# A change to a kernel

A Trainium2 kernel in raw Bass. Each change is traced through the code before it is run; then its result is given, and at the end why.

## The inputs

From the reference program:

~~~python
kernel_name = 'mk_flamingo_gated_d2_seqx_r8_4d34d0'
~~~

The reference program's inputs, by name, type and shape:

~~~text
x: float32 [32, 128, 128]
ctx_1024: float32 [32, 77, 128]
mask_BxS2_bf1: bool [32, 77]
g_xattn: float32 [2]
g_ffn: float32 [2]
L0_xattn_W_q: float32 [16, 128, 8]
L0_xattn_W_k: float32 [16, 128, 8]
L0_xattn_W_v: float32 [16, 128, 8]
L0_xattn_W_o: float32 [128, 128]
L0_xattn_b_o: float32 [128]
L0_ffn_w1: float32 [512, 128]
L0_ffn_conv_w: float32 [512, 1, 3]
L0_ffn_conv_b: float32 [512]
L0_ffn_w2: float32 [128, 512]
L1_xattn_g_x: float32 [128]
L1_xattn_b_x: float32 [128]
L1_xattn_g_l: float32 [128]
L1_xattn_b_l: float32 [128]
L1_xattn_Wq: float32 [128, 1024]
L1_xattn_Wkv: float32 [128, 2048]
L1_xattn_Wout: float32 [1024, 128]
L1_xattn_g_o: float32 [128]
L1_xattn_b_o: float32 [128]
L1_ffn_Wg: float32 [8, 128]
L1_ffn_W1: float32 [8, 256, 128]
L1_ffn_W2: float32 [8, 256, 128]
L1_ffn_W3: float32 [8, 128, 256]
~~~

## The kernel

This version passes the check below. Parts that the changes do not touch are left out, as marked.

~~~python
import concourse.bass as bass
from concourse import mybir
from contextlib import ExitStack
FP32 = mybir.dt.float32
FP16 = mybir.dt.float16
INT32 = mybir.dt.int32
UINT32 = mybir.dt.uint32
UINT8 = mybir.dt.uint8
ALU = mybir.AluOpType
ACT = mybir.ActivationFunctionType
AX = mybir.AxisListType
B, S, D = 32, 128, 128
# ... lines 13 to 21 left out
E, MH = 8, 2
T = 256
ROW = 2 * 128 + 16
TILES = (2 * B * S + E * (T - 1)) // T
ROWS = E * B * S + (TILES - 2 * B * S // T) * T
# ... lines 27 to 51 left out
        last = dve.bn_stats(bn[:, b], w.X[:, b])
    link(last)
    for b in range(B):
        last = dve.bn_aggr(w.mv[:, b], bn[:, b])
    link(last)
def linker(eng, sem, base=0):
    n = [0]
    def link(ins):
        n[0] += 1
        ins.then_inc(sem, 1)
        eng.wait_ge(sem, base + n[0])
    return link
class Memory:
# ... lines 65 to 70 left out
    def sb(self, name, shape, dt=FP32):
        return self.stack.enter_context(self.nc.sbuf_tensor(f"{self.tag}_{name}", shape, dt))
    def sem(self, name):
        if self.spent is None:
            return self.stack.enter_context(self.nc.semaphore(f"{self.tag}_{name}"))
        self.spent.append(self.nc.alloc_semaphore(f"{self.tag}_{name}"))
        return self.spent[-1]
    def block(self):
        return self.stack.enter_context(self.nc.Block())
def setup(nc, a, w, bank):
    with Memory(nc, "setup", w.spent) as m:
# ... lines 82 to 87 left out
        nat_moe = m.sb("nat_moe", [128, 2, E * MH, D])
        nat_w3 = m.sb("nat_w3", [128, E * MH, D])
        nat_g = m.sb("nat_g", [E, 1, D])
# ... lines 91 to 102 left out
        iota_i = m.sb("iota_i", [128, E], INT32)
        row_i, is_low = m.sb("row_i", [128, 1], INT32), m.sb("is_low", [128, 2], INT32)
        rows_in, blank_in, tile_i = m.sem("rows_in"), m.sem("blank_in"), m.sb("tile_i", [1, TILES], INT32)
        x_in = [m.sem(f"x_in{i}") for i in range(4)]
        ctx_in, l0_in, ffn_in, l1_in, moe_in, small_in = (
            m.sem(n) for n in ("ctx_in", "l0_in", "ffn_in", "l1_in", "moe_in", "small_in"))
        made, tanh_done, summed, quant_done, chain, tiles_done, hi_done, lo_done, plain_hi, mask_done, pchain = (
            m.sem(n) for n in ("made", "tanh_done", "summed", "quant_done", "chain", "tiles_done", "hi_done",
                               "lo_done", "plain_hi", "mask_done", "pchain"))
# ... lines 112 to 135 left out
        def lows(k):
            return sum(lo is not None for _, _, _, lo, _ in tiles[:k])
# ... lines 138 to 146 left out
        def _(sp):
# ... lines 148 to 159 left out
            sp.dma_start(w.tokens.rearrange("(t p) r -> p t r", p=128),
                         w.blank[:].unsqueeze(1).broadcast_to([128, ROWS // 128, ROW])).then_inc(w.cleared, 16)
        @block.scalar
        def _(act):
            act.dma_start(gates[:, 0:2], a["gx"].rearrange("(o n) -> o n", o=1).broadcast_to([128, 2])).then_inc(small_in, 16)
            act.dma_start(gates[:, 2:4], a["gf"].rearrange("(o n) -> o n", o=1).broadcast_to([128, 2])).then_inc(small_in, 16)
# ... lines 166 to 175 left out
            act.dma_start(mask_rows[:], a["mask"].rearrange("(o b) c -> o (b c)", o=1).broadcast_to([128, B * C])).then_inc(small_in, 16)
            for i, src in enumerate((a["bo0"], a["go1"], a["bo1"])):
                act.dma_start(rows[:, i], src.rearrange("(o n) -> o n", o=1).broadcast_to([128, D])).then_inc(small_in, 16)
# ... lines 179 to 238 left out
        def _(pool):
            link = linker(pool, pchain)
            link(pool.memset(w.ident[:], 0.0))
            link(pool.memset(w.identh[:], 0.0))
            pool.affine_select(out=w.ident[:], in_=w.ident[:], compare_op=ALU.not_equal, fill=1.0, base=0,
                               pattern=[[-1, 128]], channel_multiplier=1).then_inc(made, 1)
            pool.memset(ones[:], 1.0).then_inc(made, 1)
            pool.affine_select(out=w.identh[:], in_=w.identh[:], compare_op=ALU.not_equal, fill=1.0, base=0,
                               pattern=[[-1, 128]], channel_multiplier=1).then_inc(made, 1)
            pool.iota(row_i[:], pattern=[[0, 1]], base=0, channel_multiplier=1).then_inc(rows_in, 1)
            link(pool.iota(iota_i[:], pattern=[[1, E]], base=0, channel_multiplier=0))
            link(pool.tensor_copy(w.iota[:], iota_i[:]))
# ... lines 251 to 253 left out
            link(pool.affine_select(out=w.lower[:], in_=w.lower[:], compare_op=ALU.is_ge, fill=0.0, base=-1,
                                    pattern=[[1, 128]], channel_multiplier=-1))
            pool.memset(w.ones_h[:], 1.0)
            pool.tensor_scalar(w.region[:], w.iota[:], float(B * S), None, ALU.mult)
            link(pool.memset(w.upper_e[:], 1.0))
            link(pool.affine_select(out=w.upper_e[:], in_=w.upper_e[:], compare_op=ALU.is_ge, fill=0.0, base=0,
                                    pattern=[[1, E], [-1, E]], channel_multiplier=0))
            link(pool.iota(tile_i[:], pattern=[[1, TILES]], base=0, channel_multiplier=0))
# ... lines 262 to 267 left out
        def _(dve):
# ... lines 269 to 307 left out
            dve.wait_ge(rows_in, 1)
# ... lines 309 to 317 left out
            for n, dst in enumerate((w.q0h, w.q0l, w.k0h, w.k0l)):
                heads = comp[:, n].rearrange("p (j i d) -> p i j d", j=G, d=DK0)
                for i in range(HG):
                    dve.tensor_copy(dst[:, i], heads[:, i].unsqueeze(2).broadcast_to([128, G, PARTS, DK0]))
            for k, (src, _, hi, lo, scale) in enumerate(tiles):
# ... lines 323 to 328 left out
                if lo is not None:
# ... lines 330 to 339 left out
def split_transposed(nc, w, bank, tag, jobs, before=None, after=None):
    with Memory(nc, tag, w.spent) as m:
        for at, job in enumerate(jobs):
# ... lines 343 to 345 left out
            job.ready, job.turned, job.high, job.split = (m.sem(f"{x}_{n}") for x in ("ready", "turned", "high", "split"))
            job.banks = [bank[2 * at + u][:, 0:CH * rows].rearrange("p (c r) -> p c r", r=rows) for u in range(2)]
        chain = m.sem("chain")
        pre, post = (work(m) if work is not None else None for work in (before, after))
# ... lines 350 to 369 left out
        def _(dve):
            if pre is not None:
# ... lines 372 to 375 left out
            if post is not None:
# ... lines 377 to 391 left out
        def _(act):
            for job in jobs:
                def copy(k, u):
# ... lines 395 to 397 left out
                    for dst in (job.whole[:, u], job.hi(chunk)):
                        if job.gain is None:
# ... lines 400 to 419 left out
def project0(nc, w, bank, xh, xl, ch, cl, qst, kst, vals):
    with Memory(nc, "project0") as m:
        q_high, k_high = m.sb("q_high", [128, 2, CH, S], FP16), m.sb("k_high", [128, 2, CH, C], FP16)
        q_done, q_hi, q_lo, k_done, k_hi, k_lo, v_done, v_hi, v_out, biased = (
            m.sem(n) for n in ("q_done", "q_hi", "q_lo", "k_done", "k_hi", "k_lo", "v_done", "v_hi", "v_out", "biased"))
# ... lines 425 to 498 left out
        def _(pool):
            for k in range(NCH):
                rows = w.X[:, CH * k:CH * k + CH, :]
                pool.tensor_tensor(rows, rows, w.bias0[:].unsqueeze(1).broadcast_to([S, CH, D]), ALU.add).then_inc(biased, 1)
def attention0(nc, w, bank, qst, kst, vals):
    with Memory(nc, "attention0") as m:
# ... lines 505 to 514 left out
        (scored, maxed, shifted, exped, p_split, mixed, totalled, inverted, normed, heads_hi, heads_lo, projected, added,
         bn_done) = (
            m.sem(n) for n in ("scored", "maxed", "shifted", "exped", "p_split", "mixed", "totalled", "inverted", "normed",
                               "heads_hi", "heads_lo", "projected", "added", "bn_done"))
        turned_in = [m.sem(f"turned_in{u}") for u in range(2)]
# ... lines 520 to 537 left out
        def _(sp):
            for b in range(B):
# ... lines 540 to 542 left out
                sp.dma_start_transpose(turned_h[:, b % 2].unsqueeze(1), heads_h[:, b % 2]).then_inc(turned_in[b % 2], 16)
                sp.wait_ge(heads_lo, b + 1)
                sp.dma_start_transpose(turned_l[:, b % 2].unsqueeze(1), heads_l[:, b % 2]).then_inc(turned_in[b % 2], 16)
        @block.tensor
        def _(pe):
# ... lines 548 to 556 left out
            def scores_by_key(pair):
# ... lines 558 to 564 left out
                for n in units(pair):
                    for i in range(HG):
                        last = pe.matmul(score_t[n % 4][:, i], negmax[:, n % G, i:i + 1].broadcast_to([S, C]), w.identh[:],
# ... lines 568 to 623 left out
        def _(dve):
# ... lines 625 to 627 left out
            def normalise(b):
# ... lines 629 to 631 left out
                dve.reciprocal(recip[:], summed[:, :, DK0]).then_inc(inverted, 1)
                dve.wait_ge(inverted, b + 1)
                dve.tensor_tensor(heads_out[:, b % 2], summed[:, :, 0:DK0], recip[:].unsqueeze(2).broadcast_to([S, H, DK0]),
# ... lines 635 to 674 left out
def feed_forward0(nc, w, bank):
    with Memory(nc, "feed_forward0") as m:
# ... lines 677 to 685 left out
        (rsqrt_done, normed_in, scales, rounded_in, quant, turned, rows_hi, rows_lo, conved, activated, silued, returned,
         scale_in, biased_in, whole_in, projected, added, chain, achain, out_scale_in) = (
            m.sem(n) for n in ("rsqrt_done", "normed_in", "scales", "rounded_in", "quant", "turned", "rows_hi", "rows_lo",
                               "conved", "activated", "silued", "returned", "scale_in", "biased_in",
                               "whole_in", "projected", "added", "chain", "achain", "out_scale_in"))
        turned_in = [m.sem(f"turned_in{c}") for c in range(CH)]
# ... lines 692 to 840 left out
        def _(dve):
# ... lines 842 to 877 left out
            def residual(n, c):
# ... lines 879 to 881 left out
                dve.scalar_tensor_tensor(row, out_p.unsqueeze(1), out_of[:, c:c + 1], row, ALU.mult, ALU.add).then_inc(added, 1)
# ... lines 883 to 915 left out
def mask_keys(w, kv, jobs):
    def memory(m):
        diff = m.sb("diff", [D, 2, B // 2, C], FP16)
        steps = m.sem("steps")
        def work(dve, link):
# ... lines 921 to 923 left out
            latent0 = [kv[:, x, 0, 0:1].broadcast_to([D, B // 2, C]) for x in halves]
# ... lines 925 to 947 left out
        return work
    return memory
def context_scale(w):
    def memory(m):
        t1, t2, bn, mv = m.sb("t1", [C, B]), m.sb("t2", [C, B]), m.sb("bn", [C, B, 6]), m.sb("mv", [C, B, 2])
        def work(dve, link):
            for b in range(B):
                last = dve.bn_stats(bn[:, b], w.ctx[0:C, b])
            link(last)
            for b in range(B):
                last = dve.bn_aggr(mv[:, b], bn[:, b])
            link(last)
            rsqrt(dve, link, w.rstd_c[:], mv[:, :, 1], t1[:], t2[:])
            dve.scalar_tensor_tensor(w.shift_c[:], mv[:, :, 0], -1.0, w.rstd_c[:], ALU.mult, ALU.mult)
        return work
    return memory
class Programs:
    def __init__(self, gpsimd, sync, tensor, scalar, vector):
        self.gpsimd, self.sync, self.tensor, self.scalar, self.vector = gpsimd, sync, tensor, scalar, vector
def attention1(m, w, bank, kv):
    HI, LO, MAX = 0, 1, 2
    BATCH = 4
    th, tl = m.sb("th", [D, G, HG, S], FP16), m.sb("tl", [D, G, HG, S], FP16)
    negmax = m.sb("negmax", [S, G, HG], FP16)
    probs_l, probs_c = m.sb("probs_l", [S, 2, HG, S]), m.sb("probs_c", [C, 2, HG, S])
    ph_l, ph_c = m.sb("ph_l", [S, 2, HG, S], FP16), m.sb("ph_c", [C, 2, HG, S], FP16)
    pl_l, pl_c = m.sb("pl_l", [S, 2, HG, S], FP16), m.sb("pl_c", [C, 2, HG, S], FP16)
    vh_l, vh_c = m.sb("vh_l", [S, 2, H, DK1 + 1], FP16), m.sb("vh_c", [C, 2, H, DK1 + 1], FP16)
    vl_l, vl_c = m.sb("vl_l", [S, 2, H, DK1 + 1], FP16), m.sb("vl_c", [C, 2, H, DK1 + 1], FP16)
    recip = m.sb("recip", [S, HG])
    heads_out = w.ctx[:, 16:32].rearrange("p (u t) d -> p u (t d)", u=2).rearrange("p u (h k) -> p u h k", k=DK1)
    heads_h, heads_l = m.sb("heads_h", [S, 2, 2, DK1 * H // 2], FP16), m.sb("heads_l", [S, 2, 2, DK1 * H // 2], FP16)
    turned_h, turned_l = m.sb("turned_h", [D, 2, H // 2, S], FP16), m.sb("turned_l", [D, 2, H // 2, S], FP16)
    out, zn, normed_x = w.ctx[:, 0:2 * BATCH], w.ctx[:, 2 * BATCH:3 * BATCH], w.ctx[:, 3 * BATCH:4 * BATCH]
    bn, mv, bn_x = m.sb("bn", [S, BATCH, 6]), m.sb("mv", [S, BATCH, 2]), m.sb("bn_x", [S, BATCH, 6])
    rstd, shift, part, power = m.sb("rstd", [S, 2, BATCH]), m.sb("shift", [S, 2, BATCH]), m.sb("part", [S, BATCH]), m.sb("power", [S, BATCH])
# ... lines 984 to 990 stand in the diff
    place, slot = m.sb("place", [S, 2, BATCH]), m.sb("slot", [S, 2, 2, BATCH], UINT32)
# ... lines 992 to 1000 stand in the diff
    doubled = w.doubled
    turned_x = [m.sem(f"turned_x{u}") for u in range(2)]
    (ones_in, t_done, t_hi, t_lo, scored, maxed, shifted, exped_l, exped_c, p_split, v_done, v_hi, v_out, mixed, normed, heads_hi,
     heads_lo, projected, out_copied, out_read, out_normed, scaled, summed, x_read, biased, nchain, chain) = (
        m.sem(n) for n in ("ones_in", "t_done", "t_hi", "t_lo", "scored", "maxed", "shifted", "exped_l", "exped_c",
                           "p_split", "v_done", "v_hi", "v_out", "mixed", "normed", "heads_hi", "heads_lo", "projected",
                           "out_copied", "out_read", "out_normed", "scaled", "summed", "x_read", "biased", "nchain", "chain"))
    turned_in = [m.sem(f"turned_in{u}") for u in range(2)]
    t_bank = bank[0][:, :].rearrange("p (h s) -> p h s", s=S)
    score = [bank[1 + i][:, 0:2 * KV].rearrange("p (h k) -> p h k", k=KV) for i in range(2)]
    by_key_l = bank[3][:, :].rearrange("p (h s) -> p h s", s=S)
    by_key_c = bank[4][0:C, :].rearrange("p (h s) -> p h s", s=S)
    mix = bank[5][:, 0:HG * (DK1 + 1)].rearrange("p (h k) -> p h k", k=DK1 + 1)
    VW = HG * DK1
    v_l, v_c = bank[6][:, 0:VW], bank[6][0:C, VW:2 * VW]
    out_p = bank[7][:, 0:D]
    gates = bank[7][:, 128:128 + E * BATCH]
    rank = bank[7][:, 256:256 + E * BATCH].rearrange("p (c e) -> p c e", e=E)
    count = bank[7][:, 384:384 + E]
    LAT, CTX = slice(0, S), slice(S, KV)
    VALUES_AHEAD = 3
    UNITS = B * G
    BATCHES = B // BATCH
    ROUTED = 14
    def unit(n):
        return (n // G, n % G, n // G % 2)
    def ending(b, lag):
        k, rest = divmod(b - lag, BATCH)
        return k if rest == 0 and 0 <= k < BATCHES else None
    def sequences(body):
        for b in range(B + ROUTED):
            body(b)
    def batch(k):
        return slice(BATCH * k, BATCH * k + BATCH)
    def gpsimd(pool):
        def probs_low(b, g):
# ... lines 1037 to 1042 left out
        def add_bias(k):
            rows = w.X[:, batch(k), :]
            pool.tensor_tensor(rows, rows, w.bias1[:].unsqueeze(1).broadcast_to([S, BATCH, D]), ALU.add).then_inc(biased, 1)
        def gain(k):
            pool.wait_ge(out_normed, k + 1)
            pool.tensor_tensor(zn[:], zn[:], w.gain1[:].unsqueeze(1).broadcast_to([S, BATCH, D]), ALU.mult).then_inc(scaled, 1)
        def residual(k):
            rows = w.X[:, batch(k), :]
            pool.wait_ge(scaled, k + 1)
            pool.wait_ge(biased, k + 1)
            pool.tensor_tensor(rows, zn[:], rows, ALU.add).then_inc(summed, 1)
        def heads_low(t, half):
            whole = heads_out[:, t % 2, 8 * half:8 * half + 8].rearrange("p h k -> p (h k)")
            pool.wait_ge(heads_hi, 2 * t + half + 1)
            if t >= 2:
                pool.wait_ge(turned_in[t % 2], 64 * (t // 2))
            pool.tensor_tensor(heads_l[:, t % 2, half], whole, heads_h[:, t % 2, half], ALU.subtract).then_inc(heads_lo, 1)
        link = linker(pool, pchain)
        def row_scale(i, var, mean, eps):
            y, z = rstd[:, i], shift[:, i]
            link(pool.tensor_scalar(part[:], var, eps, None, ALU.add))
            link(pool.tensor_tensor(y, part[:], power[:], ALU.pow))
            for _ in range(1):
                link(pool.tensor_tensor(z, y, y, ALU.mult))
                link(pool.tensor_tensor(z, z, part[:], ALU.mult))
                link(pool.tensor_scalar(z, z, -0.5, 1.5, ALU.mult, ALU.add))
                link(pool.tensor_tensor(y, y, z, ALU.mult))
            link(pool.tensor_scalar(z, mean, -1.0, None, ALU.mult))
            return pool.tensor_tensor(z, z, y, ALU.mult)
        def out_scale(k):
            pool.wait_ge(chain, k + 1)
            row_scale(0, mv[:, :, 1], mv[:, :, 0], EPS * WS * WS).then_inc(out_scaled, 1)
        def x_scale(k):
            pool.wait_ge(xchain, k + 1)
            row_scale(1, w.mv[:, batch(k), 1], w.mv[:, batch(k), 0], EPS).then_inc(x_scaled, 1)
        def fill(k):
            u = k % 2
            pool.wait_ge(pay_hi, k + 1)
            pool.iota(pay[:, u].bitcast(INT32)[:, :, :, D:D + 1].rearrange("p i c o -> p i (c o)"),
                      pattern=[[1, 2], [2 * S, BATCH]], base=2 * S * BATCH * k, channel_multiplier=2).then_inc(numbered, 1)
            pool.tensor_tensor(pay[:, u, 0, :, D:2 * D], normed_x, pay[:, u, 0, :, 0:D], ALU.subtract).then_inc(pay_lo, 1)
        def differ(k):
            pool.wait_ge(topped, 2 * k + 2)
            if k:
# ... lines 1087 to 1100 stand in the diff
            pool.tensor_tensor(at_it[:], is_it[:], spot[:].unsqueeze(1).broadcast_to([S, 2, BATCH, E]), ALU.mult).then_inc(multiplied, 1)
        def count_up(k):
            pool.wait_ge(tallied, k + 1)
            pool.wait_ge(ranked, k + 1)
            if k == 0:
                pool.tensor_copy(so_far[:], tally[:]).then_inc(counted_up, 1)
            else:
                pool.wait_ge(counted_up, k)
                pool.tensor_tensor(so_far[:], so_far[:], tally[:], ALU.add).then_inc(counted_up, 1)
        def send(k, q):
            u, i, c = k % 2, q // BATCH, q % BATCH
            if q == 0:
                if k == 0:
                    pool.wait_ge(w.cleared, 16)
                    pool.wait_ge(padded, 1)
                pool.wait_ge(placed, k + 1)
                if k >= 2:
                    pool.wait_ge(sent[u], 16 * 2 * BATCH * (k // 2))
                link(pool.tensor_copy(slot[:, u], place[:]))
                pool.wait_ge(numbered, k + 1)
                pool.wait_ge(pay_lo, k + 1)
            if i == 1 and c == 0:
                pool.wait_ge(doubled[u], 16 * (k // 2 + 1))
            pool.indirect_dma_start(w.tokens, bass.IndirectOffsetOnAxis(ap=slot[:, u, i, c:c + 1], axis=0),
                                    pay[:, u, i, c], None).then_inc(sent[u], 16)
        def body(b):
            for g in range(G):
                if b < B:
                    probs_low(b, g)
                if g == 1 and 1 <= b <= B:
# ... lines 1131 to 1155 stand in the diff
                    multiply(k)
                if k is not None and g == 1:
                    count_up(k)
                for q in range(2 * BATCH):
# ... lines 1160 to 1165 stand in the diff
    def sync(sp):
        def heads(t, half):
            sp.wait_ge(heads_hi, 2 * t + half + 1)
            sp.dma_start_transpose(turned_h[:, t % 2, 4 * half:4 * half + 4, :],
                                   heads_h[:, t % 2, half]).then_inc(turned_in[t % 2], 16)
            sp.wait_ge(heads_lo, 2 * t + half + 1)
            sp.dma_start_transpose(turned_l[:, t % 2, 4 * half:4 * half + 4, :],
                                   heads_l[:, t % 2, half]).then_inc(turned_in[t % 2], 16)
        def rows(k):
            u = k % 2
            if k >= 2:
                sp.wait_ge(gated, k - 1)
            sp.wait_ge(pay_lo, k + 1)
            for c in range(BATCH):
                sp.dma_start_transpose(rows_t[:, u, c], pay[:, u, 0, c, 0:2 * D]).then_inc(turned_x[u], 16)
            if k >= 2:
                sp.wait_ge(sent[u], 16 * 2 * BATCH * (k // 2))
            sp.dma_start(pay[:, u, 1, :, 0:2 * D], pay[:, u, 0, :, 0:2 * D]).then_inc(doubled[u], 16)
        def body(t):
            if t < B:
                if t >= 2:
                    sp.wait_ge(projected, t - 1)
                for half in range(2):
                    heads(t, half)
            k = ending(t, 7)
            if k is not None:
                rows(k)
        sequences(body)
    def tensor(pe):
        def three(dst, pairs):
            for i, (x, y) in enumerate(pairs):
                last = pe.matmul(dst, x, y, start=i == 0, stop=i == 2)
            return last
        def make_t(b, g, u):
            if late(b * G + g):
                pe.wait_ge(t_lo, b * G + g)
# ... lines 1202 to 1211 left out
            last.then_inc(scored, 1)
        def scores_by_key(b, g, u):
            pe.wait_ge(t_lo, b * G + (g + 1))
            pe.wait_ge(maxed, b * G + (g + 1))
            for dst, part, width, exped in ((by_key_l, LAT, S, exped_l), (by_key_c, CTX, C, exped_c)):
                if late(b * G + g):
                    pe.wait_ge(exped, b * G + g)
                kh, kl = kv[:, b, HI, part], kv[:, b, LO, part]
                pe.matmul(dst, kh, th[:, g], start=True, stop=False)
                pe.matmul(dst, kl, th[:, g], start=False, stop=False)
                pe.matmul(dst, kh, tl[:, g], start=False, stop=False)
                for h in range(HG):
                    last = pe.matmul(dst[:, h], negmax[:, g, h:h + 1].broadcast_to([S, width]), w.identh[:],
                                     start=False, stop=h == HG - 1)
                last.then_inc(shifted, 1)
        def mix_values(b, g, u):
            pe.wait_ge(p_split, b * G + (g + 1))
            pe.wait_ge(v_out, b * G + (g + 1))
            if late(b * G + g):
                pe.wait_ge(normed, b * G + g)
            for h in range(HG):
                v = HG * g + h
                products = [(ph_l[:, g % 2, h], vh_l[:, u, v]), (ph_l[:, g % 2, h], vl_l[:, u, v]), (pl_l[:, g % 2, h], vh_l[:, u, v]),
                            (ph_c[:, g % 2, h], vh_c[:, u, v]), (ph_c[:, g % 2, h], vl_c[:, u, v]), (pl_c[:, g % 2, h], vh_c[:, u, v])]
                for i, (x, y) in enumerate(products):
                    last = pe.matmul(mix[:, h], x, y, start=i == 0, stop=i == len(products) - 1)
            last.then_inc(mixed, 1)
        def values(b, g, u):
            if late(b * G + g):
                pe.wait_ge(v_out, b * G + g)
            cols = slice(VW * g, VW * g + VW)
            for dst, part in ((v_l, LAT), (v_c, CTX)):
                kh, kl = kv[:, b, HI, part], kv[:, b, LO, part]
                last = three(dst, ((kh, w.v1h[:, cols]), (kh, w.v1l[:, cols]), (kl, w.v1h[:, cols])))
            last.then_inc(v_done, 1)
        def project(t):
            pe.wait_ge(turned_in[t % 2], 64 * (t // 2 + 1))
            if late(t):
                pe.wait_ge(out_copied, t)
            k = ending(t, 7)
            if k is not None:
                pe.wait_ge(topped, 2 * k + 1)
            k = ending(t, 9)
            if k is not None:
                pe.wait_ge(rank_read, k + 1)
            for i in range(H // 2):
                for j, (x, wt) in enumerate(((turned_h, w.o1h), (turned_h, w.o1l), (turned_l, w.o1h))):
                    last = pe.matmul(out_p, x[:, t % 2, i], wt[:, i], start=i == 0 and j == 0, stop=i == H // 2 - 1 and j == 2)
            last.then_inc(projected, 1)
        def choose(k):
            u = k % 2
            pe.wait_ge(turned_x[u], 16 * BATCH * (k // 2 + 1))
            pe.wait_ge(out_copied, min(BATCH * k + 7, B))
            if k:
                pe.wait_ge(rank_read, k)
            for c in range(BATCH):
                products = [(i, j) for i in range(2) for j in range(2)]
                for n, (i, j) in enumerate(products):
                    last = pe.matmul(gates[:, E * c:E * c + E], rows_t[:, u, c, i], w.wgt[:, j], start=n == 0, stop=n == 3)
            last.then_inc(gated, 1)
        def number(k):
            pe.wait_ge(selected, k + 1)
            pe.wait_ge(out_copied, min(BATCH * k + 9, B))
            if k:
                pe.wait_ge(counted_up, k)
            pe.matmul(rank, w.lower[:], sel[:, k % 2], start=True, stop=False)
            for c in range(BATCH - 1):
                last = pe.matmul(rank[:, c + 1:BATCH], w.ones_h[:],
                                 sel[:, k % 2, c:c + 1].broadcast_to([S, BATCH - 1 - c, E]), start=False,
                                 stop=k == 0 and c == BATCH - 2)
            if k:
                last = pe.matmul(rank, w.ones_h[:], so_far[:].unsqueeze(1).broadcast_to([S, BATCH, E]), start=False, stop=True)
            last.then_inc(ranked, 1)
        def body(b):
            for g in range(G):
                n = b * G + g
                if n < UNITS:
                    scores_by_key(*unit(n))
                if n + 2 < UNITS:
                    make_t(*unit(n + 2))
                if n + 1 < UNITS:
                    scores(*unit(n + 1))
                if 1 <= n <= UNITS:
                    mix_values(*unit(n - 1))
                if n + VALUES_AHEAD < UNITS:
                    values(*unit(n + VALUES_AHEAD))
# ... lines 1298 to 1304 stand in the diff
                    number(k)
        for g in range(2):
            make_t(0, g, 0)
            values(0, g, 0)
        scores(0, 0, 0)
        pe.wait_ge(ones_in, 4)
        for g in range(2, VALUES_AHEAD):
            values(0, g, 0)
        sequences(body)
        pe.wait_ge(counted_up, BATCHES)
        pe.matmul(count, w.ones_h[:], so_far[:], start=True, stop=True).then_inc(counted, 1)
    def scalar(act):
        def t_high(b, g, u):
            act.wait_ge(t_done, b * G + (g + 1))
            act.activation(th[:, g], t_bank, ACT.Copy, scale=1.0 / AS).then_inc(t_hi, 1)
        def exp(b, g, u):
            act.wait_ge(shifted, 2 * (b * G) + (2 * g + 1))
            if late(b * G + g, 2):
                act.wait_ge(mixed, b * G + (g - 1))
            if late(b * G + g, 2):
                act.wait_ge(p_split, b * G + (g - 1))
            for dst in (probs_l, ph_l):
                last = act.activation(dst[:, g % 2], by_key_l, ACT.Exp)
            last.then_inc(exped_l, 1)
            act.wait_ge(shifted, 2 * (b * G) + (2 * g + 2))
            for dst in (probs_c, ph_c):
                last = act.activation(dst[:, g % 2], by_key_c, ACT.Exp, bias=w.mask_bias[:, 0, b:b + 1])
            last.then_inc(exped_c, 1)
        def values_out(b, g, u):
            act.wait_ge(v_done, b * G + (g + 1))
            if late(b, 2) and g == 0:
                act.wait_ge(mixed, (b - 1) * G)
            for dst, src in ((vh_l, v_l), (vh_c, v_c)):
                last = act.activation(dst[:, u, HG * g:HG * g + HG, 0:DK1], src.rearrange("p (h k) -> p h k", k=DK1),
                                      ACT.Copy, scale=1.0 / WS)
            last.then_inc(v_hi, 1)
# ... lines 1341 to 1346 left out
        def copy_out(t):
# ... lines 1348 to 1350 left out
            act.activation(out[:, t % (2 * BATCH)], out_p, ACT.Copy).then_inc(out_copied, 1)
        def out_norm(k):
            act.wait_ge(out_scaled, k + 1)
# ... lines 1354 to 1360 left out
        def normalise_x(k):
            act.wait_ge(x_scaled, k + 1)
# ... lines 1363 to 1367 left out
            last.then_inc(rows_in, 1)
        def pay_high(k):
            u = k % 2
            act.wait_ge(rows_in, k + 1)
            if k >= 2:
                act.wait_ge(sent[u], 16 * 2 * BATCH * (k // 2))
                act.wait_ge(doubled[u], 16 * (k // 2))
                act.wait_ge(turned_x[u], 16 * BATCH * (k // 2))
            act.activation(pay[:, u, 0, :, 0:D], normed_x, ACT.Copy).then_inc(pay_hi, 1)
        def gate_exp(k):
            act.wait_ge(diffed, k + 1)
            act.activation(expd[:], diff[:], ACT.Exp, scale=1.0 / WS).then_inc(gexped, 1)
        def one_more(k):
            act.wait_ge(gexped, k + 1)
            act.activation(w.share[:, batch(k), 1], expd[:], ACT.Copy, bias=1.0).then_inc(onced, 1)
        def other_share(k):
            act.wait_ge(inverted, k + 1)
            act.activation(w.share[:, batch(k), 1], w.share[:, batch(k), 0], ACT.Copy, bias=1.0, scale=-1.0).then_inc(w.shared, 1)
        def body(b):
            for g in range(G):
                n = b * G + g
                if g == 2 and 2 <= b < B + 2:
                    copy_out(b - 2)
                if n < UNITS:
                    exp(*unit(n))
                if g == 1 and 1 <= b <= B:
                    heads_high(b - 1, 1)
                if g == 3 and b < B:
                    heads_high(b, 0)
                if n + 2 < UNITS:
                    t_high(*unit(n + 2))
                if n + VALUES_AHEAD < UNITS:
                    values_out(*unit(n + VALUES_AHEAD))
                k = ending(b, 6)
                if k is not None and g == 1:
                    out_norm(k)
                k = ending(b, 8)
                if k is not None and g == 0:
# ... lines 1406 to 1418 stand in the diff
            values_out(0, g, 0)
        for g in range(2, VALUES_AHEAD):
            values_out(0, g, 0)
        sequences(body)
    def vector(dve):
        def t_low(b, g, u):
            dve.wait_ge(t_hi, b * G + (g + 1))
            dve.scalar_tensor_tensor(tl[:, g].rearrange("p h s -> p (h s)"), bank[0][:, :], 1.0 / AS,
                                     th[:, g].rearrange("p h s -> p (h s)"), ALU.mult, ALU.subtract).then_inc(t_lo, 1)
        def maximum(b, g, u):
            dve.wait_ge(scored, b * G + (g + 1))
            for i in range(2):
                last = dve.tensor_reduce(negmax[:, g, 2 * i:2 * i + 2], score[i], AX.X, ALU.max, negate=True)
            last.then_inc(maxed, 1)
        def values_low(b, g, u):
            dve.wait_ge(v_hi, b * G + (g + 1))
            for dst, high, src in ((vl_l, vh_l, v_l), (vl_c, vh_c, v_c)):
                cols = slice(HG * g, HG * g + HG)
                last = dve.scalar_tensor_tensor(dst[:, u, cols, 0:DK1], src.rearrange("p (h k) -> p h k", k=DK1), 1.0 / WS,
                                                high[:, u, cols, 0:DK1], ALU.mult, ALU.subtract)
            last.then_inc(v_out, 1)
        def normalise(b, g, u):
            dve.wait_ge(mixed, b * G + (g + 1))
            dve.reciprocal(recip[:], mix[:, :, DK1]).then_inc(nchain, 1)
            dve.wait_ge(nchain, b * G + (g + 1))
            if late(b, 2) and g == 0:
                dve.wait_ge(heads_lo, (b - 1) * 2)
            dve.tensor_tensor(heads_out[:, u, HG * g:HG * g + HG], mix[:, :, 0:DK1],
                              recip[:].unsqueeze(2).broadcast_to([S, HG, DK1]), ALU.mult).then_inc(normed, 1)
        def statistics(t):
            dve.wait_ge(out_copied, t + 1)
            dve.bn_stats(bn[:, t % BATCH], out[:, t % (2 * BATCH)]).then_inc(out_read, 1)
        def aggregate(t):
            dve.wait_ge(out_read, t + 1)
            if t % BATCH == 0 and t:
                dve.wait_ge(out_scaled, t // BATCH)
            last = dve.bn_aggr(mv[:, t % BATCH], bn[:, t % BATCH])
            if t % BATCH == BATCH - 1:
                last.then_inc(chain, 1)
        def statistics_x(k):
            dve.wait_ge(summed, k + 1)
            for i in range(BATCH):
                last = dve.bn_stats(bn_x[:, i], w.X[:, BATCH * k + i])
            last.then_inc(x_read, 1)
        def aggregate_x(k):
            dve.wait_ge(x_read, k + 1)
            for i in range(BATCH):
                last = dve.bn_aggr(w.mv[:, BATCH * k + i], bn_x[:, i])
            last.then_inc(xchain, 1)
        def top_two(k):
            dve.wait_ge(gated, k + 1)
            if k:
                dve.wait_ge(diffed, k)
            dve.tensor_copy(gate[:].rearrange("p c e -> p (c e)"), gates).then_inc(topped, 1)
            dve.wait_ge(topped, 2 * k + 1)
            for c in range(BATCH):
                last = dve.max(top[:, c], gate[:, c])
# ... lines 1476 to 1486 stand in the diff
        def places(k):
            dve.wait_ge(multiplied, k + 1)
            dve.tensor_reduce(place[:], at_it[:], AX.X, ALU.add).then_inc(placed, 1)
        def tallies(k):
            dve.wait_ge(selected, k + 1)
            if k:
                dve.wait_ge(counted_up, k)
            dve.tensor_reduce(tally[:], sel[:, k % 2].rearrange("p c e -> p e c"), AX.X, ALU.add).then_inc(tallied, 1)
        def shares(k):
            dve.wait_ge(onced, k + 1)
            dve.reciprocal(w.share[:, batch(k), 0], w.share[:, batch(k), 1]).then_inc(inverted, 1)
        def body(b):
            for g in range(G):
                n = b * G + g
                if n + 1 < UNITS:
                    maximum(*unit(n + 1))
                if g == 0 and 1 <= n <= UNITS:
                    normalise(*unit(n - 1))
                if n + 2 < UNITS:
                    t_low(*unit(n + 2))
                if g > 0 and n < UNITS:
                    normalise(*unit(n - 1))
                if n + VALUES_AHEAD < UNITS:
                    values_low(*unit(n + VALUES_AHEAD))
                if g == 3 and 2 <= b < B + 2:
                    statistics(b - 2)
                    aggregate(b - 2)
                k = ending(b, 7)
                if k is not None and g == 1:
                    statistics_x(k)
# ... lines 1517 to 1528 stand in the diff
                k = ending(b, 11)
                if k is not None and g == 0:
                    find(k)
                if k is not None and g == 1:
                    places(k)
        for x, value in ((vh_l, 1.0), (vh_c, 1.0), (vl_l, 0.0), (vl_c, 0.0)):
            dve.memset(x[:, :, :, DK1:DK1 + 1], value).then_inc(ones_in, 1)
        for g in range(2):
            t_low(0, g, 0)
            values_low(0, g, 0)
        maximum(0, 0, 0)
        for g in range(2, VALUES_AHEAD):
            values_low(0, g, 0)
        sequences(body)
        link = linker(dve, xchain, BATCHES)
        dve.wait_ge(counted, 1)
        link(dve.tensor_scalar(blocks[:], count[0:1], float(T - 1), None, ALU.add))
        link(dve.tensor_copy(blocks_i[:], blocks[:]))
        link(dve.tensor_single_scalar(blocks_i[:], blocks_i[:], T.bit_length() - 1, ALU.arith_shift_right))
        link(dve.tensor_copy(blocks[:], blocks_i[:]))
        link(dve.tensor_tensor(pairs[:], w.upper_e[:], blocks[:].unsqueeze(1).broadcast_to([1, E, E]), ALU.mult))
        link(dve.tensor_reduce(upto[:], pairs[:], AX.X, ALU.add))
        link(dve.tensor_tensor(past[:], w.tile_iota[:].unsqueeze(2).broadcast_to([1, TILES, E]),
                               upto[:].unsqueeze(1).broadcast_to([1, TILES, E]), ALU.is_ge))
        link(dve.tensor_reduce(expert[:], past[:], AX.X, ALU.add))
        link(dve.tensor_tensor(past[:], past[:], blocks[:].unsqueeze(1).broadcast_to([1, TILES, E]), ALU.mult))
        link(dve.tensor_reduce(before_it[:], past[:], AX.X, ALU.add))
        link(dve.tensor_tensor(before_it[:], w.tile_iota[:], before_it[:], ALU.subtract))
        link(dve.tensor_scalar(before_it[:], before_it[:], float(T), None, ALU.mult))
        link(dve.scalar_tensor_tensor(before_it[:], expert[:], float(B * S), before_it[:], ALU.mult, ALU.add))
        link(dve.tensor_scalar(expert[:], expert[:], float(E - 1), float(MH), ALU.min, ALU.mult))
        dve.tensor_copy(w.table[:, 0], before_it[:]).then_inc(w.tabled, 1)
        dve.tensor_copy(w.table[:, 1], expert[:]).then_inc(w.tabled, 1)
    return Programs(gpsimd, sync, tensor, scalar, vector)
def experts(m, a, w, bank, keys):
    LAG = 3
# ... lines 1565 to 1578 left out
    (h_done, tanhed, halved, hid_in, hid_hi, hid_lo, y_done, y_copied, summed, finished) = (
        m.sem(n) for n in ("h_done", "tanhed", "halved", "hid_in", "hid_hi", "hid_lo", "y_done", "y_copied", "summed",
# ... lines 1581 to 1608 left out
    def tensor(pe):
# ... lines 1610 to 1631 left out
        def expert(n):
            return pe.value_load(w.table[0:1, 1, n:n + 1], min_val=0, max_val=MH * (E - 1))
# ... lines 1634 to 1702 left out
    def gpsimd(pool):
        def send(n):
            pool.wait_ge(y_copied, n + 1)
            pool.wait_ge(id_in[n % RI], 16 * (n // RI + 1))
            for r in range(T // S):
                pool.indirect_dma_start(w.outputs, bass.IndirectOffsetOnAxis(ap=ids[:, n % RI, r].bitcast(UINT32), axis=0),
# ... lines 1709 to 1737 left out
def flamingo(nc, a):
    with ExitStack() as stack:
        def sb(name, shape, dt=FP32):
            return stack.enter_context(nc.sbuf_tensor(name, shape, dt))
# ... lines 1742 to 1749 left out
        w.iota = sb("iota", [128, E])
# ... lines 1751 to 1763 left out
        w.wgt = sb("wgt", [D, 2, E], FP16)
        w.moeh, w.moel = sb("moeh", [D, 2, E * MH, 128], FP16), sb("moel", [D, 2, E * MH, 128], FP16)
        w.w3h, w.w3l = sb("w3h", [128, E * MH, D], FP16), sb("w3l", [128, E * MH, D], FP16)
        w.moe_out = sb("moe_out", [128, 1])
        w.lower, w.ones_h = sb("lower", [128, 128], FP16), sb("ones_h", [128, 128], FP16)
        w.region, w.upper_e, w.tile_iota = sb("region", [128, E]), sb("upper_e", [1, E, E]), sb("tile_iota", [1, TILES])
# ... lines 1770 to 1829 left out
~~~

## The check

Each version is built for the chip and then run in the instruction-level simulator with its race detector on. The run must end, and the outputs must be finite and agree with the reference within bounds. A version can fail by a data race, a semaphore race, a deadlock, NaN or inf, wrong values, a read of memory that it has not written, or a refusal by the build. The simulator fills memory that was never written with NaN and refuses most reads of bytes that still belong to an earlier tile.

## Change 1, to the kernel above

~~~diff
--- before.py
+++ after.py
@@ -984,7 +984,7 @@
     pay = m.sb("pay", [S, 2, 2, BATCH, ROW], FP16)
     rows_t = m.sb("rows_t", [D, 2, BATCH, 2, S], FP16)
     gate = m.sb("gate", [S, BATCH, E])
-    top, index, chosen = m.sb("top", [S, BATCH, 8]), m.sb("index", [S, BATCH, 8], UINT32), m.sb("chosen", [S, BATCH, 2])
+    top, index, iotas = m.sb("top", [S, BATCH, 8]), m.sb("index", [S, BATCH, 8], UINT32), m.sb("iotas", [S, 2 * BATCH * E], UINT32)
     diff, expd = m.sb("diff", [S, BATCH]), m.sb("expd", [S, BATCH])
     is_it, at_it, spot = m.sb("is_it", [S, 2, BATCH, E]), m.sb("at_it", [S, 2, BATCH, E]), m.sb("spot", [S, BATCH, E])
     sel, so_far, tally = m.sb("sel", [S, 2, BATCH, E], FP16), m.sb("so_far", [S, E], FP16), m.sb("tally", [S, E])
@@ -992,9 +992,9 @@
     blocks, blocks_i, upto = m.sb("blocks", [1, E]), m.sb("blocks_i", [1, E], INT32), m.sb("upto", [1, E])
     pairs, past = m.sb("pairs", [1, E, E]), m.sb("past", [1, TILES, E])
     expert, before_it = m.sb("expert", [1, TILES]), m.sb("before_it", [1, TILES])
-    (xchain, pchain, out_scaled, x_scaled, rows_in, gated, topped, indexed, diffed, gexped, onced, inverted, selected, ranked,
+    (xchain, pchain, out_scaled, x_scaled, rows_in, gated, topped, indexed, compared, diffed, gexped, onced, inverted, selected, ranked,
      rank_read, multiplied, placed, tallied, counted_up, pay_hi, pay_lo, numbered, padded, counted) = (
-        m.sem(n) for n in ("xchain", "pchain", "out_scaled", "x_scaled", "rows_in", "gated", "topped", "indexed", "diffed",
+        m.sem(n) for n in ("xchain", "pchain", "out_scaled", "x_scaled", "rows_in", "gated", "topped", "indexed", "compared", "diffed",
                            "gexped", "onced", "inverted", "selected", "ranked", "rank_read", "multiplied", "placed", "tallied",
                            "counted_up", "pay_hi", "pay_lo", "numbered", "padded", "counted"))
     sent = w.sent
@@ -1087,14 +1087,9 @@
                 pool.wait_ge(gexped, k)
             pool.tensor_tensor(diff[:], top[:, :, 1], top[:, :, 0], ALU.subtract).then_inc(diffed, 1)
         def select(k):
-            pool.wait_ge(indexed, k + 1)
-            if k:
-                pool.wait_ge(placed, k)
-            link(pool.tensor_copy(chosen[:], index[:, :, 0:2]))
-            for i in range(2):
-                for c in range(BATCH):
-                    last = pool.tensor_scalar(is_it[:, i, c], w.iota[:], chosen[:, c, i:i + 1], None, ALU.is_equal)
-            link(last)
+            pool.wait_ge(compared, k + 1)
+            if k >= 2:
+                pool.wait_ge(ranked, k - 1)
             pool.tensor_tensor(sel[:, k % 2], is_it[:, 0], is_it[:, 1], ALU.add).then_inc(selected, 1)
         def multiply(k):
             pool.wait_ge(rank_read, k + 1)
@@ -1131,25 +1126,26 @@
                     heads_low(b - 1, 1)
                 if g == 3 and b < B:
                     heads_low(b, 0)
-                k = ending(b, 0)
-                if k is not None and g == 3:
-                    add_bias(k)
+                if b < BATCHES and g == 0:
+                    add_bias(b)
                 k = ending(b, 6)
                 if k is not None and g == 0:
                     out_scale(k)
                 if k is not None and g == 2:
                     gain(k)
+                k = ending(b, 7)
+                if k is not None and g == 0:
                     residual(k)
-                k = ending(b, 7)
                 if k is not None and g == 2:
                     x_scale(k)
                 k = ending(b, 8)
                 if k is not None and g == 2:
                     fill(k)
                 k = ending(b, 9)
-                if k is not None and g == 2:
+                if k is not None and g == 3:
                     differ(k)
-                if k is not None and g == 3:
+                k = ending(b, 10)
+                if k is not None and g == 1:
                     select(k)
                 k = ending(b, 11)
                 if k is not None and g == 0:
@@ -1160,6 +1156,7 @@
                     k = ending(b - (2 + q) // G, 11)
                     if k is not None and g == (2 + q) % G:
                         send(k, q)
+        pool.iota(iotas[:].rearrange("p (n e) -> p n e", e=E), pattern=[[0, 2 * BATCH], [1, E]], base=0, channel_multiplier=0)
         link(pool.memset(power[:], -0.5))
         pool.memset(pay[:, :, :, :, 2 * D + 2:ROW].rearrange("p u i c r -> p (u i c) r"), 0.0).then_inc(padded, 1)
         sequences(body)
@@ -1298,7 +1295,7 @@
                 if 2 <= b < B + 2 and g == 1:
                     project(b - 2)
                 k = ending(b, 9)
-                if k is not None and g == 0:
+                if k is not None and g == 2:
                     choose(k)
                 k = ending(b, 10)
                 if k is not None and g == 3:
@@ -1406,13 +1403,12 @@
                     normalise_x(k)
                 if k is not None and g == 1:
                     pay_high(k)
-                k = ending(b, 9)
-                if k is not None and g == 3:
-                    gate_exp(k)
                 k = ending(b, 10)
                 if k is not None and g == 0:
+                    gate_exp(k)
+                if k is not None and g == 1:
                     one_more(k)
-                if k is not None and g == 2:
+                if k is not None and g == 3:
                     other_share(k)
         for g in range(2):
             t_high(0, g, 0)
@@ -1476,11 +1472,15 @@
             last.then_inc(topped, 1)
         def which(k):
             dve.wait_ge(topped, 2 * k + 2)
-            if k:
-                dve.wait_ge(selected, k)
             for c in range(BATCH):
                 last = dve.max_index(index[:, c], top[:, c], gate[:, c])
             last.then_inc(indexed, 1)
+        def compare(k):
+            dve.wait_ge(indexed, k + 1)
+            if k:
+                dve.wait_ge(multiplied, k)
+            dve.tensor_tensor(is_it[:], index[:, :, 0:2].rearrange("p c i -> p i c").unsqueeze(3).broadcast_to([S, 2, BATCH, E]),
+                              iotas[:].rearrange("p (i c e) -> p i c e", i=2, e=E), ALU.is_equal).then_inc(compared, 1)
         def find(k):
             dve.wait_ge(ranked, k + 1)
             dve.tensor_tensor(spot[:], rank, w.region[:].unsqueeze(1).broadcast_to([S, BATCH, E]), ALU.add).then_inc(rank_read, 1)
@@ -1517,12 +1517,13 @@
                 if k is not None and g == 2:
                     aggregate_x(k)
                 k = ending(b, 9)
-                if k is not None and g == 1:
+                if k is not None and g == 3:
                     top_two(k)
+                k = ending(b, 10)
+                if k is not None and g == 0:
+                    which(k)
+                    compare(k)
                 if k is not None and g == 2:
-                    which(k)
-                k = ending(b, 10)
-                if k is not None and g == 1:
                     shares(k)
                 if k is not None and g == 3:
                     tallies(k)
~~~

### Trace

1. Hunks, in the diff's order.
- Buffers: `chosen` [S, BATCH, 2] FP32 is removed. `iotas` [S, 64] UINT32 is added, 256 bytes per partition against 32.
- Semaphores: `compared` is added.
- `select`: the waits on `indexed` and `placed`, the copy to `chosen` and eight `tensor_scalar` compares go. Waits on `compared` and, for k >= 2, on `ranked` >= k - 1 come in.
- GpSimd `body`: `add_bias(b)` at b < 8, g 0. `residual` goes to lag 7 g 0, `differ` to lag 9 g 3, `select` to lag 10 g 1.
- GpSimd prologue: an unlinked `pool.iota(iotas...)`.
- PE `body`: `choose(k)` moves from lag 9 g 0 to lag 9 g 2. It touches `gates` in bank 7 and `gated`.
- ACT `body`: `gate_exp`, `one_more` and `other_share` go to lag 10, g 0, 1 and 3.
- DVE: `which` loses its wait on `selected`. The new `compare` writes `is_it` from `index` and `iotas`.
- DVE `body`: `top_two` goes to lag 9 g 3, `which` and `compare` to lag 10 g 0, `shares` to lag 10 g 2.

2. Who writes `iotas` before `compare(0)` reads it? GpSimd runs the iota ahead of `link(pool.memset(power[:], -0.5))` and ahead of every `summed` increment. The iota itself raises no semaphore. The Trainium skill's GPSIMD page says that each Q7 core starts instruction N+1 only after its own share of N, and that an instruction completes when all eight cores are done. A later GpSimd completion therefore covers the iota. DVE passes `dve.wait_ge(summed, k + 1)` in `statistics_x(0)` at b = 7, before `compare(0)` at b = 10. The bytes are ordered and written: 8 repeats of 0..7.

3. Is the new operand legal and right? `index[:, :, 0:2]` viewed as (i, c) and broadcast over e has steps 1, 8, 0 and counts 2, 4, 8. That is three free dims. `iotas` has steps 32, 8, 1, and `is_it` is contiguous. All three are in SBUF from partition 0, and there are 64 elements on each side. The values are at most 7, exact in fp32. The old compare set is_it[i, c, e] from chosen[c, i] == e, and the new one does the same. Whether the builder's iota takes a UINT32 output is not shown; the Trainium skill does not say. That leaves a small doubt.

4. Can `compare(k)` overwrite `is_it` while it is still read? Its readers are `select(k-1)` and `multiply(k-1)`, both on GpSimd. `dve.wait_ge(multiplied, k)` covers `multiply(k-1)`, and `select(k-1)` is earlier on the same engine. `index` is now written and read only by DVE, with `indexed` between the write and the read. This closes.

5. `select` dropped the wait on `placed`; what did that protect?
- `at_it`: `multiply(k)` waits on `rank_read` >= k + 1, raised by `find(k)`, which DVE runs after `places(k-1)`. Covered.
- `sel[:, k % 2]` against `number(k-2)`: for k = 2, `ranked` >= 1 is exactly `number(0)`; for k = 7, `ranked` >= 6 is `number(5)`. Covered.
- `sel` against `tallies(k-2)`: `compare(k)` is later on the strict-FIFO DVE queue and raises `compared`. Covered.
- `spot`: `find(k)` waits on `ranked` >= k + 1, which needs `select(k)`, issued after `multiply(k-1)` on GpSimd. Covered.

6. Early bias and later residual: `add_bias(0..7)` run at b = 0..7 on separate batches of `w.X`. `residual(0)` at b = 7 g 0 waits on `scaled` >= 1 and `biased` >= 1, both raised earlier by GpSimd (`gain(0)` at b = 6 g 2, `add_bias(0)` at b = 0). `statistics_x(0)` waits on `summed` >= 1 at DVE b = 7 g 1, and `x_scale(0)` follows at GpSimd b = 7 g 2. No cycle shows here.

7. `choose(k)` at g 2 is now behind `project(b - 2)` at g 1 of the same b. First trip: k = 0, b = 9. At g 1 PE issues `project(7)`. Does `project(7)` need anything from `choose(0)`? Its lines are `k = ending(t, 7)`, `if k is not None:`, `pe.wait_ge(topped, 2 * k + 1)`. With t = 7, divmod(0, 4) = (0, 0), so k = 0 and PE waits for `topped` >= 1.

8. Who raises `topped`? Only `top_two`: the `tensor_copy` of `gates` raises it, and so does the last instruction of its `dve.max` loop. `top_two(0)` is the first caller, at DVE b = 9 g 3, and it opens with `dve.wait_ge(gated, k + 1)`, so `gated` >= 1. `gated` is raised only by `last.then_inc(gated, 1)` in `choose`. `choose(0)` is at PE b = 9 g 2, behind the blocked wait in `project(7)` on PE's own instruction stream.

9. Could the wait be passed over? A `wait_ge` on PE holds that sequencer. The Trainium skill's TensorE page allows only LDWEIGHTS to be pulled ahead of in-flight matmuls, with the MATMULs in program order. `choose(0)` cannot run first. The cycle is `project(7)` -> `topped` 1 -> `top_two(0)` -> `gated` 1 -> `choose(0)` -> `project(7)`. Before the change, `choose(0)` at g 0 stood ahead of `project(7)` at g 1, which left the chain open.

10. Do other trips matter? For k = 1, b = 13: `project(11)` waits on `topped` >= 3, and `choose(1)` again comes after it. For k = 6, b = 33: `project(31)` waits on `topped` >= 13 ahead of `choose(6)`. For k = 7, b = 37 there is no project. The first trip already stops the run.

11. Bank 7 under the new order: `choose(k)` waits on `out_copied` >= min(4k + 7, B), which for k = 0 is 7. After `project(7)` the copy that matters, `copy_out(7)`, raises it to 8. The ACT read of `out_p` by `copy_out(7)` and the PE write of `gates` in bank 7 would be unordered by this count. PE's waits at g 2 (`exped_l`, `t_lo`, `v_out`) reach only ACT's g 1 work. This is a bank conflict in principle, but the PE writes involved stand behind the wait that is never met, so it cannot appear first.

12. The rest of the order: `differ(0)` at b = 9 g 3 needs `topped` >= 2, `gate_exp(0)` needs `diffed`, `one_more(0)` needs `gexped`, `shares(0)` needs `onced`, and `other_share(0)` needs `inverted`. The slots run forward: 9.3, 10.0, 10.1, 10.2, 10.3. This chain adds no second cycle.

13. Ranking: the cycle of steps 7 to 9 is certain on every schedule and is met at b = 9. The bank 7 overlap of step 11 lies behind it. The iota dtype of step 3 is only a doubt about the build. The forecast is that PE stops in `project(7)`, with DVE waiting on `gated`, and the run never ends.

Verdict before the run: it deadlocks (chance of passing: 2 in 100).

### Result

The version deadlocked.

~~~text
DeadlockException: Deadlock detected!
simulate(): machine quiescent with 55 timeline(s) still parked — deadlock:
  core 0 I-10079: parked on SemWait { wait: SyncWait { sync_type: semaphore, id: 214, ant_name: Some("attention1_exped_l"), wait_mode: sem_ge_imm, wait_value: Some(39), wait_reg: None }, receive_overhead_ns: 35 }
  core 0 I-11685: parked on SemWait { wait: SyncWait { sync_type: semaphore, id: 224, ant_name: Some("attention1_projected"), wait_mode: sem_ge_imm, wait_value: Some(8), wait_reg: None }, receive_overhead_ns: 0 }
  core 0 I-15678: parked on SemWait { wait: SyncWait { sync_type: semaphore, id: 136, ant_name: Some("attention1_topped"), wait_mode: sem_ge_imm, wait_value: Some(1), wait_reg: None }, receive_overhead_ns: 29 }
[cut]
~~~

## Trying a fix

Steps 7 to 9 found it: I-15678, parked on `topped` >= 1, is `project(7)`; `projected` >= 8 fits SP's `heads(9, 0)`. The message is cut. Repair: `project(4k + 8)` takes the `topped` wait, and `choose` counts `copy_out(4k + 7)`, closing step 11 too.

~~~diff
--- before.py
+++ after.py
@@ -1246,5 +1246,5 @@
             if late(t):
                 pe.wait_ge(out_copied, t)
-            k = ending(t, 7)
+            k = ending(t, 8)
             if k is not None:
                 pe.wait_ge(topped, 2 * k + 1)
@@ -1259,5 +1259,5 @@
             u = k % 2
             pe.wait_ge(turned_x[u], 16 * BATCH * (k // 2 + 1))
-            pe.wait_ge(out_copied, min(BATCH * k + 7, B))
+            pe.wait_ge(out_copied, min(BATCH * k + 8, B))
             if k:
                 pe.wait_ge(rank_read, k)
~~~

`project(8)` at b = 10 g 1 now follows `choose(0)`, and `top_two(0)` at b = 9 g 3 needs no later PE work. `choose(0)` waits for `copy_out(7)`, fed by `project(7)` one slot earlier, so bank 7 stays ordered; for k = 6 and 7 the count is capped at 32. No memory is added, and the build has already accepted `iotas`. A fault behind the deadlock, in a left-out line, is the remaining risk. Chance of passing: 87 in 100.

The patched version passed the check.

The run confirms that the cycle is gone and that no second fault showed; the patched version was not run on a chip. The lag in `project` and the count in `choose` were changed together: no run tested `min(BATCH * k + 8, B)` alone. The patch cures the fault and keeps every move of the change. It gives up `choose(k)` running beside `copy_out(4k + 7)`, an overlap that shared bank 7.

## Why change 1 failed

The code decides this: a wait whose only source depends on work that stands behind the wait on the same instruction stream is never met. Before the change, `choose(0)` at g 0 preceded `project(7)` at g 1, so the lag of 7 named a result already on its way.

The second hunk does not break the cycle. Its rule is the Trainium skill's on PSUM: two engines must not access one bank and quadrant at once, even in different columns. With `choose(0)` behind `project(7)`, the ACT read of `out_p` must end before PE writes `gates`.

A chip would hang too. The wait is unsatisfiable by program order, and the Trainium skill's page on debugging hangs lists unsatisfiable semaphore waits as a cause (not run).

The trace in hindsight. The trace's forecast of a deadlock was right, and steps 7 to 9 decided it. Step 13 is false in "with DVE waiting on `gated`": `top_two(0)` stands at g 3, but at g 2 `maximum` for unit 39 already waits for `scored` >= 40. PE issues that unit's scores at g 2, behind `project(7)`, so DVE never reaches the `gated` wait. Step 11's bank 7 overlap is a real second fault by the printed lines, unreached in the failing run; the patched version orders it. Step 3's doubt about the UINT32 iota is settled for the check: the failing version built and ran, and the patched version keeps the line and passes.

To carry over. When a producer is moved later on an engine's instruction stream, check every wait on that same engine that its result feeds, directly or through other engines. Where such a wait would now stand ahead of the producer it needs, shift its lag, and check that what the wait protects is still ordered. Recount the completion counts that the moved block itself waits for, because one more user of its PSUM bank or buffer may now precede it.
